# A change to a kernel

A Trainium2 kernel in raw Bass. Each change is traced through the code before it is run; then its result is given, and at the end why.

## The inputs

From the reference program:

~~~python
kernel_name = 'mk_prb_d1_jaxref_r4_e74d09'
~~~

The reference program's inputs, by name, type and shape:

~~~text
L0_attn_x: float32 [4, 2048, 256]
L0_attn_Wq: float32 [256, 256]
L0_attn_bq: float32 [256]
L0_attn_Wk: float32 [256, 256]
L0_attn_bk: float32 [256]
L0_attn_Wv: float32 [256, 256]
L0_attn_bv: float32 [256]
L0_attn_Wo: float32 [256, 256]
L0_attn_bo: float32 [256]
L0_ffn_k0: bool [512, 1024]
L0_ffn_k1: bool [1024, 1024]
L0_ffn_k2: bool [1024, 256]
L0_ffn_s0: float32 []
L0_ffn_s1: float32 []
L0_ffn_s2: float32 []
~~~

## The kernel

This version passes the check below. Parts that the changes do not touch are left out, as marked.

~~~python
from contextlib import ExitStack
import numpy as np
import concourse.bass as bass
from concourse import mybir
ALU = mybir.AluOpType
ACT = mybir.ActivationFunctionType
AX = mybir.AxisListType
F32 = mybir.dt.float32
F32R = mybir.dt.float32r
BF16 = mybir.dt.bfloat16
U8 = mybir.dt.uint8
I32 = mybir.dt.int32
P = 128
B, N, D, H = 4, 2048, 256, 16
DH = D // H
T = B * N
G = B * H
F = 1024
C = 512
NC = T // C
CB = N // C
TT = C // P
DT = D // P
FT = F // P
KT = N // P
PARTS = 2
AUG = 3 * DH
ROWS = AUG + PARTS
EPS = 1e-5
PART_BUFS = 4
FFN_WEIGHTS_AT = 4
COLUMNS = [CB // 2 * (r % 2) + r // 2 for r in range(CB)]
HALF = DH // 2
SCALE = 1.0 / float(np.sqrt(np.float32(D)))
SAFE = 40.0
THETA = 10000.0
HEADS = 4
PASSES = G // HEADS
STEPS = HEADS * KT
PBUF = 4
FFN_FROM = 2
PIECES = 4
SUMS = 2 * FT
FIRST, SECOND, THIRD = range(3)
GROUPS = (FT // 2, FT // 2, 1)
GROUPS_PER_PASS = sum(GROUPS)
BURSTS = (2, 1, 2, 2, 1) * 2
ROUNDS = [(KT * j + sum(BURSTS[:n]), BURSTS[n]) for j in range(HEADS) for n in range(len(BURSTS))]
PROJECT_AT = (3 * len(BURSTS) + 1, 3 * len(BURSTS) + 4)
VISITS_PER_ROUND = ((4, 2, 2), (3, 3, 2), (6, 5, 5))
K_LAST = FT - 2
def stage_parts(layer):
    if layer < THIRD:
        return [(0, k, low) for k in range((DT, FT)[layer]) for low in range(2)]
    return [(t, k, low) for ks in (range(K_LAST), range(K_LAST, FT)) for t in range(TT // 2) for k in ks for low in range(2)]
def visits():
    out = []
    for layer in (FIRST, SECOND, THIRD):
        parts = [(layer, group, stage, *part) for group in range(GROUPS[layer]) for stage in range(2) for part in stage_parts(layer)]
        while parts:
            for count in VISITS_PER_ROUND[layer]:
                out.append(parts[:count])
                parts = parts[count:]
    return out
def first_of(layer, stage, part):
    return part == stage_parts(layer)[0]
def last_of(layer, stage, part):
    return part == stage_parts(layer)[-1]
def rounds():
    left, out, ends = visits(), [], []
    for at, (first, count) in enumerate(ROUNDS):
        n = 3 if count == 2 else 0
        out.append(left[:n])
        ends.append([(layer, group) for visit in left[:n] for layer, group, stage, *part in visit
                     if stage == 1 and last_of(layer, stage, tuple(part))])
        left = left[n:]
    assert not left
    return out, ends
VISITS, ENDS = rounds()
def number_of(i, layer, group):
    return GROUPS_PER_PASS * i + sum(GROUPS[:layer]) + group
def ahead(b, r, n):
    return (b, r + n) if r + n < CB else (b + 1, r + n - CB)
def exists(last_batch, r, n):
    return not last_batch or r + n < CB
def prepare(nc, a, w, scratch):
    ctx = ExitStack()
    with ctx:
        def sb(name, shape, dt):
            return ctx.enter_context(nc.sbuf_tensor(name, shape, dt))
        def sem(name):
            return ctx.enter_context(nc.semaphore(name))
# ... lines 93 to 140 left out
        ps_t = ctx.enter_context(nc.psum_tensor("ps_t", [P, DT, C], F32))
        ps_p = ctx.enter_context(nc.psum_tensor("ps_p", [P, 2, 2, C], F32))
        ps_n = ctx.enter_context(nc.psum_tensor("ps_n", [2 * 32, C], F32))
        ps_v = ctx.enter_context(nc.psum_tensor("ps_v", [P, TT // 2, D], F32))
# ... lines 145 to 193 left out
        def here(c):
            return slice((c % CB) * C, (c % CB + 1) * C)
# ... lines 196 to 213 left out
            def store_x(c):
                u = c % 2
                sp.wait_ge(x_split, c + 1)
                sp.dma_start(hi_out[c], x_hi[:, u].bitcast(F32)).then_inc(x_stored[u], 16)
                sp.dma_start(lo_out[c], x_lo[:, u].bitcast(F32)).then_inc(x_stored[u], 16)
            def store_parts(n):
                b, r, j = n // (4 * CB), n // 4 % CB, n % 4
                u = n % PART_BUFS
                sp.wait_ge(parts_ready, n + 1)
                to = q_out[b, j, COLUMNS[r]] if j < 2 else k_out[b, j % 2, r]
                sp.dma_start(to, parts[:, u].bitcast(F32)).then_inc(parts_stored[u], 16)
# ... lines 225 to 247 left out
            def load_x(c):
                act.dma_start(x_chunk[:, c % 2], x_c[c]).then_inc(chunk_loaded[c % 2], 16)
            def deviation(c):
                u = c % 2
                act.wait_ge(var_ready, c + 1)
                nc.scalar.activation(std[:, u], moments[:, u, :, 1], ACT.Sqrt, bias=eps[:, 0:1]).then_inc(std_ready, 1)
            def normalise(c):
                u = c % 2
                act.wait_ge(ln_ready, c + 1)
                if c >= 2:
                    act.wait_ge(xn_turned, c - 1)
                for t in range(TT):
                    last = nc.scalar.activation(xn[:, u, t], x_chunk[:, u, t], ACT.Identity,
                                                bias=shift_ln[:, u, t:t + 1], scale=rstd[:, u, t:t + 1])
                last.then_inc(xn_ready, 1)
                if c + 2 < NC:
                    act.wait_ge(xn_ready, c + 1)
                    load_x(c + 2)
            def high(c):
                u = c % 2
                act.wait_ge(xn_turned, c + 1)
                if c >= 2:
                    act.wait_ge(x_stored[u], 32 * (c // 2))
                nc.scalar.activation(x_hi[:, u].rearrange("p k n -> p (k n)"), ps_t[:].rearrange("p k n -> p (k n)"),
                                     ACT.Copy).then_inc(x_high, 1)
            def part(n):
                c, j, u = n // 4, n % 4, n % PART_BUFS
                act.wait_ge(turn_done, n + 1)
                if j == 0 and c >= 2:
                    act.wait_ge(norm_done, c - 1)
                nc.scalar.activation(square[:, c % 2, j], turned[:, n % 3], ACT.Square).then_inc(square_ready, 1)
                if n >= PART_BUFS:
                    act.wait_ge(parts_stored[u], 16 * (n // PART_BUFS))
                nc.scalar.activation(parts[:, u, 0], turned[:, n % 3], ACT.Copy).then_inc(part_high, 1)
            def values(c, half):
                u = c % 2
                act.wait_ge(v_done, 2 * c + half + 1)
                if c >= 2 and half == 0:
                    act.wait_ge(v_stored[u], 16 * (c // 2))
                t = slice(half * TT // 2, (half + 1) * TT // 2)
                nc.scalar.activation(v_sb[:, u, :, t].rearrange("p h t d -> p t h d"), ps_v[:].rearrange("p t (h d) -> p t h d", d=DH),
                                     ACT.Copy).then_inc(v_ready, 1)
            def ffn_weights(r):
                if r == 0:
                    act.wait_ge(d0_ready, 1)
                    act.wait_ge(signs_ready, 1)
                    act.wait_ge(ffn_loaded, 16 * 6)
                if r < DT:
                    nc.scalar.activation(w["w0"][:, r], d0[:, r], ACT.Copy, scale=sign[:, 0:1])
                nc.scalar.activation(w["w1"][:, r], k1[:, r], ACT.Identity, bias=sign_n[:, 1:2], scale=sign2[:, 1:2])
                nc.scalar.activation(w["w2"][:, r], k2[:, r], ACT.Identity, bias=minus_one[:, 0:1], scale=2.0)
# ... lines 299 to 328 left out
        def _(pe):
            def turn(c):
                u = c % 2
                pe.wait_ge(xn_ready, c + 1)
                if c > 0:
                    pe.wait_ge(x_split, c)
                for t in range(TT):
                    for k in range(DT):
                        last = nc.tensor.transpose(ps_t[:, k, t * P:(t + 1) * P], xn[:, u, t, k * P:(k + 1) * P], ident[:])
                last.then_inc(xn_turned, 1)
            def project(n):
                c, of = n // 2, n % 2
                u = c % 2
                if n == 0:
                    pe.wait_ge(w_split, 1)
                if of == 0:
                    pe.wait_ge(x_split, c + 1)
                if n >= 2:
                    pe.wait_ge(products_ready, 2 * n - 2)
                for m in range(2):
                    for k in range(DT):
                        w_hi, w_lo = wqk_hi[:, of, k, m], wqk_lo[:, of, k, m]
                        to = ps_p[:, n % 2, m]
                        nc.tensor.matmul(to, w_hi, x_hi[:, u, k], start=(k == 0), stop=False)
                        nc.tensor.matmul(to, w_hi, x_lo[:, u, k], start=False, stop=False)
                        last = nc.tensor.matmul(to, w_lo, x_hi[:, u, k], start=False, stop=(k == DT - 1))
                last.then_inc(proj_ready, 1)
            def values(c, half):
                u = c % 2
                if 2 * c + half > 0:
                    pe.wait_ge(v_ready, 2 * c + half)
                for n in range(TT // 2):
                    t = half * TT // 2 + n
                    at = slice(t * P, (t + 1) * P)
                    for k in range(DT):
                        nc.tensor.matmul(ps_v[:, n], x_hi[:, u, k, at], wv_hi[:, k], start=(k == 0), stop=False)
                        nc.tensor.matmul(ps_v[:, n], x_hi[:, u, k, at], wv_lo[:, k], start=False, stop=False)
                        last = nc.tensor.matmul(ps_v[:, n], x_lo[:, u, k, at], wv_hi[:, k], start=False, stop=(k == DT - 1))
                last.then_inc(v_done, 1)
            def lengths(c):
                pe.wait_ge(square_ready, 4 * c + 4)
                if c == 0:
                    pe.wait_ge(consts_ready, 1)
                else:
                    pe.wait_ge(norm_used, c)
                for j in range(4):
                    rows = slice(32 * (j // 2), 32 * (j // 2 + 1))
                    last = nc.tensor.matmul(ps_n[rows], per_head[:], square[:, c % 2, j], start=(j % 2 == 0), stop=(j % 2 == 1))
                last.then_inc(norm_done, 1)
# ... lines 378 to 389 left out
            pe.wait_ge(worst_ready, 1)
            nc.tensor.transpose(ps_t[0:1, 0, 0:P], worst[:], ident[:]).then_inc(worst_turned, 1)
            pe.wait_ge(bound_ready, 1)
            nc.tensor.matmul(ps_t[0:G, 1, 0:1], ones[:], bound[:], start=True, stop=True).then_inc(bound_spread, 1)
        @block.gpsimd
        def _(pool):
# ... lines 396 to 401 left out
            def low(n):
                pool.wait_ge(part_high, n + 1)
                p = parts[:, n % PART_BUFS]
                nc.gpsimd.tensor_tensor(p[:, 1], turned[:, n % 3], p[:, 0].bitcast(F32), ALU.subtract).then_inc(parts_ready, 1)
            for n in range(4 * NC):
                u = n % 2
                pool.wait_ge(products_ready, n + 1)
                if n >= 3:
                    pool.wait_ge(parts_ready, n - 2)
                nc.gpsimd.tensor_tensor(turned[:, n % 3], by_cos[:, u], by_sin[:, u], ALU.add if n % 2 else ALU.subtract).then_inc(turn_done, 1)
                if n > 0:
                    low(n - 1)
            low(4 * NC - 1)
        @block.vector
        def _(dve):
            steps = [0]
            def done(ins, on=None):
                steps[0] += 1
                ins.then_inc(bound_step, 1)
                dve.wait_ge(bound_step, steps[0])
            def sums(c):
                u = c % 2
                dve.wait_ge(chunk_loaded[u], 16 * (c // 2 + 1))
                for t in range(TT):
                    last = nc.vector.bn_stats(stats[:, u, t], x_chunk[:, u, t])
                last.then_inc(stat_done, 1)
                dve.wait_ge(stat_done, c + 1)
                for t in range(TT):
                    last = nc.vector.bn_aggr(moments[:, u, t], stats[:, u, t])
                last.then_inc(var_ready, 1)
            def factors(c):
                u = c % 2
                dve.wait_ge(std_ready, c + 1)
                nc.vector.reciprocal(rstd[:, u], std[:, u]).then_inc(rstd_done, 1)
                dve.wait_ge(rstd_done, c + 1)
                nc.vector.scalar_tensor_tensor(out=shift_ln[:, u], in0=moments[:, u, :, 0], scalar=-1.0, in1=rstd[:, u],
                                               op0=ALU.mult, op1=ALU.mult).then_inc(ln_ready, 1)
            def products(n):
                c, pair, out, u = n // 4, n // 2, n % 2, n % 2
                if out == 0:
                    dve.wait_ge(proj_ready, pair + 1)
                if n >= 2:
                    dve.wait_ge(turn_done, n - 1)
                of = pair % 2
                nc.vector.scalar_tensor_tensor(out=by_cos[:, u], in0=ps_p[:, of, out], scalar=bqk[:, of, out:out + 1], in1=cos[:, here(c)],
                                               op0=ALU.add, op1=ALU.mult)
                nc.vector.scalar_tensor_tensor(out=by_sin[:, u], in0=ps_p[:, of, 1 - out], scalar=bqk[:, of, 1 - out:2 - out], in1=sin[:, here(c)],
                                               op0=ALU.add, op1=ALU.mult).then_inc(products_ready, 1)
            def low(c):
                u = c % 2
                dve.wait_ge(x_high, c + 1)
                nc.vector.tensor_tensor(x_lo[:, u].rearrange("p k n -> p (k n)"), ps_t[:].rearrange("p k n -> p (k n)"),
                                        x_hi[:, u].rearrange("p k n -> p (k n)").bitcast(F32), ALU.subtract).then_inc(x_split, 1)
            def keep_norms(c):
                dve.wait_ge(norm_done, c + 1)
                if c > 0:
                    dve.wait_ge(norm_used, c)
                nc.vector.tensor_tensor(norms[0:2 * 32], norms[0:2 * 32], ps_n[:], ALU.max).then_inc(norm_used, 1)
            def bound_scores():
                dve.wait_ge(norm_used, NC)
                nc.vector.tensor_reduce(worst[:], norms[:], AX.X, ALU.max).then_inc(worst_ready, 1)
                dve.wait_ge(worst_turned, 1)
                done(nc.vector.tensor_copy(worst_row[:], ps_t[0:1, 0, 0:P]))
                done(nc.vector.tensor_tensor(prod[:], worst_row[:, 0:32], worst_row[:, 32:2 * 32], ALU.mult))
                nc.vector.tensor_reduce(bound2[:], prod[:], AX.X, ALU.max).then_inc(bound2_ready, 1)
                dve.wait_ge(bound2_ready, 1)
                nc.vector.tensor_scalar(w["loose"][:], bound2[:], (SAFE / SCALE) ** 2, 0.0, ALU.is_le, ALU.is_equal).then_inc(fill_ready, 1)
            def spread_bound():
                dve.wait_ge(bound_spread, 1)
                done(nc.vector.tensor_scalar(bcol[:], ps_t[0:G, 1, 0:1], -1.0, None, ALU.mult))
                dve.wait_ge(fill_stored, 16)
                nc.vector.tensor_scalar(fill[:], fill[:].bitcast(F32), bcol[:, 0:1], None, ALU.add).then_inc(fill_ready, 1)
            nc.vector.memset(eps[:], EPS)
            nc.vector.memset(minus_one[:], -1.0)
# ... lines 476 to 518 left out
def maxima(nc, w, scratch):
    ctx = ExitStack()
    with ctx:
        def sb(name, shape, dt):
            return ctx.enter_context(nc.sbuf_tensor(name, shape, dt))
        def sem(name):
            return ctx.enter_context(nc.semaphore(name))
# ... lines 526 to 529 left out
        ps = ctx.enter_context(nc.psum_tensor("ps_max", [P, 2, N], F32))
# ... lines 531 to 539 left out
        def _(sp):
            loose = sp.value_load(w["loose"][0:1, 0:1], min_val=0, max_val=1)
            with sp.If(loose > 0):
                with sp.Fori(0, G) as g:
                    sp.wait_ge(scores_ready, KT * g + KT)
                    k_head, q_head = heads_of(scratch)
                    sp.dma_start(k_rows[0:2 * DH, :].bitcast(F32), k_head[g]).then_inc(rows_loaded, 16)
                    sp.dma_start(k_rows[2 * DH:AUG, :].bitcast(F32), k_head[g, 0:2]).then_inc(rows_loaded, 16)
                    sp.dma_start(q_rows[0:DH, :].bitcast(F32), q_head[g, 0:2]).then_inc(rows_loaded, 16)
                    sp.dma_start(q_rows[DH:2 * DH, :].bitcast(F32), q_head[g, 0:2]).then_inc(rows_loaded, 16)
                    sp.dma_start(q_rows[2 * DH:AUG, :].bitcast(F32), q_head[g, 2:4]).then_inc(rows_loaded, 16)
                    sp.wait_ge(shift_ready, g + 1)
                    for n in range(PARTS):
# ... lines 553 to 555 left out
        def _(pe):
            loose = pe.value_load(w["loose"][0:1, 0:1], min_val=0, max_val=1)
            with pe.If(loose > 0):
                pe.sem_inc(scores_ready, KT)
                with pe.Fori(0, G) as g:
                    pe.wait_ge(rows_loaded, 16 * 5 * g + 16 * 5)
                    for t in range(KT):
                        pe.wait_ge(scores_used, KT * g + (t + 1))
                        for c in range(CB):
                            last = nc.tensor.matmul(ps[:, t % 2, c * C:(c + 1) * C], q_rows[:, t * P:(t + 1) * P],
                                                    k_rows[:, c * C:(c + 1) * C], start=True, stop=True)
                        last.then_inc(scores_ready, 1)
                pe.wait_ge(scores_used, KT * G + 2)
        @block.vector
        def _(dve):
            loose = dve.value_load(w["loose"][0:1, 0:1], min_val=0, max_val=1)
            with dve.If(loose > 0):
                dve.sem_inc(scores_used, 2)
                dve.sem_inc(shift_stored, 16 * PARTS)
                with dve.Fori(0, G) as g:
                    for t in range(KT):
                        dve.wait_ge(scores_ready, KT * g + (KT + t + 1))
                        nc.vector.tensor_reduce(least[:, t:t + 1], ps[:, t % 2], AX.X, ALU.max, negate=True).then_inc(scores_used, 1)
                    dve.wait_ge(scores_used, KT * g + (KT + 2))
                    dve.wait_ge(shift_stored, 16 * PARTS * g + 16 * PARTS)
                    nc.vector.tensor_copy(parts[:, 0], least[:]).then_inc(split_step, 1)
                    dve.wait_ge(split_step, g + 1)
                    nc.vector.tensor_tensor(parts[:, 1], least[:], parts[:, 0].bitcast(F32), ALU.subtract).then_inc(shift_ready, 1)
GROUP_ROWS = P // 2
LOADS = 2 * (2 + 4)
def heads_of(scratch):
    return (scratch[name].rearrange("am (g e) n -> g am e n", e=HALF) for name in ("k", "q"))
def load_rows(sp, scratch, g, q_rows, k_rows, loaded):
# ... lines 589 to 591 left out
    for w in range(2):
        at = GROUP_ROWS * w
        here = slice(w * N // 2, (w + 1) * N // 2)
        sp.dma_start(k_rows[at:at + 2 * DH, :].bitcast(F32), k_head[g]).then_inc(loaded, 16)
        sp.dma_start(k_rows[at + 2 * DH:at + AUG, :].bitcast(F32), k_head[g, 0:2]).then_inc(loaded, 16)
        sp.dma_start(q_flat[at:at + DH].bitcast(F32), q_head[g, 0:2, :, here]).then_inc(loaded, 16)
        sp.dma_start(q_flat[at + DH:at + 2 * DH].bitcast(F32), q_head[g, 0:2, :, here]).then_inc(loaded, 16)
        sp.dma_start(q_flat[at + 2 * DH:at + AUG].bitcast(F32), q_head[g, 2:4, :, here]).then_inc(loaded, 16)
        sp.dma_start(q_flat[at + AUG:at + ROWS].bitcast(F32), shift[g, w]).then_inc(loaded, 16)
def attend(nc, a, w, scratch, out):
    ctx = ExitStack()
    with ctx:
        def sb(name, shape, dt):
            return ctx.enter_context(nc.sbuf_tensor(name, shape, dt))
        def sem(name):
            return ctx.enter_context(nc.semaphore(name))
        k_rows = sb("k_rows", [P, 2, N], F32R)
        q_rows = sb("q_rows", [P, 2, CB // 2, C], F32R)
        v_ones = sb("v_ones", [P, 2, KT, 2 * DH], F32)
        probs = sb("probs", [P, PBUF, N], F32)
        heads = sb("heads", [P, 2, C], F32)
        sums = sb("sums", [P, 2, C], F32)
        raw = sb("raw", [P, 2, C], F32)
# ... lines 615 to 620 left out
        rest = sb("rest_sum", [P, TT, D], F32)
        bo = sb("bo", [P, D], F32)
        wo = sb("wo", [P, DT, D], F32)
        bv = sb("bv", [P, DT], F32)
        headsT = sb("headsT", [P, DT, C], F32)
        y = sb("y", [P, TT, D], F32)
        bv_wide = y[:, 0].rearrange("p (k n) -> p k n", k=DT)
        last_headsT = probs[:, :, 0:DT * C].rearrange("p r (k n) -> p r k n", k=DT)
        last_y = probs[:, :, DT * C:DT * C + TT * D].rearrange("p r (t d) -> p r t d", t=TT)
        ps_s = ctx.enter_context(nc.psum_tensor("ps_s", [P, 2, 2, C], F32))
        ps_o = ctx.enter_context(nc.psum_tensor("ps_o", [P, C], F32))
        ps_f = ctx.enter_context(nc.psum_tensor("ps_f", [P, 2, C], F32))
        ps_y = ctx.enter_context(nc.psum_tensor("ps_y", [P, TT // 2, D], F32))
        rows_loaded = [sem(f"rows_loaded{u}") for u in range(2)]
        v_loaded = [sem(f"v_loaded{u}") for u in range(2)]
        consts_loaded = sem("out_consts_loaded")
        xT_loaded = sem("xT_loaded")
        x_loaded = sem("x_loaded")
        y_loaded = sem("y_loaded")
        last_loaded = [sem(f"last_loaded{r}") for r in range(CB)]
        bv_spread = sem("bv_spread")
        bias_made = sem("bias_made")
        bias_ready = sem("bias_ready")
        rows_set = sem("rows_set")
        ones_set = sem("ones_set")
        turn_begun = sem("turn_begun")
        scores_ready = sem("scores_ready")
        probs_ready = sem("probs_ready")
        pv_done = sem("pv_done")
        raw_ready = sem("raw_ready")
        tail_begun = sem("tail_begun")
        sums_spread = sem("sums_spread")
        sums_inverted = sem("sums_inverted")
        heads_ready = sem("heads_ready")
        heads_stored = [sem(f"heads_stored{u}") for u in range(2)]
        stage_done = sem("stage_done")
        group_done = sem("group_done")
        part_ready = sem("part_ready")
        projected = sem("projected")
        projected_used = sem("projected_used")
        high_ready = sem("high_ready")
        group_used = sem("group_used")
        rest_ready = sem("rest_ready")
        rest_stored = sem("rest_stored")
        y_stored = sem("y_stored")
        last_done = sem("last_done")
        last_ready = sem("last_ready")
        v_src = scratch["v"]
        out_rows = scratch["heads"].rearrange("(g d) n -> g d n", d=DH)
        hi_src, lo_src = (scratch[name].rearrange("c (k p) n -> c p k n", p=P) for name in ("xn_hi", "xn_lo"))
        x_src = a["x"].rearrange("b (r t p) d -> b r p t d", p=P, t=TT)
        rest_out = scratch["rest"].rearrange("(b r t p) d -> b r p t d", b=B, p=P, t=TT)
        heads_src = scratch["heads"].rearrange("(b k p) (r n) -> b r p k n", b=B, p=P, n=C)
        y_out = out.rearrange("b (r t p) d -> b r p t d", p=P, t=TT)
        block = ctx.enter_context(nc.Block())
        @block.sync
        def _(sp):
            def load_head(g, u):
                load_rows(sp, scratch, g, q_rows[:, u], k_rows[:, u], rows_loaded[u])
            def load_v(g, u):
                sp.dma_start(v_ones[:, u, :, 0:DH], v_src[g]).then_inc(v_loaded[u], 16)
            def load_x(i):
                sp.dma_start(xT_hi[:].bitcast(F32), hi_src[i]).then_inc(xT_loaded, 16)
                sp.dma_start(xT_lo[:].bitcast(F32), lo_src[i]).then_inc(xT_loaded, 16)
            def store_head(i, j):
                u = j % 2
                sp.wait_ge(heads_ready, HEADS * i + (j + 1))
                for c in range(CB):
                    sp.dma_start(out_rows[HEADS * i + j, :, c * C:(c + 1) * C], heads[32 * c:32 * c + DH, u]).then_inc(heads_stored[u], 16)
            def one_pass(b, r, last):
                i = CB * b + r
                projects = b > 0
                sp.wait_ge(rest_stored, 16 * i + 16)
                sp.sem_inc(turn_begun, 1)
                sp.dma_start(rest[:], x_src[b, r]).then_inc(x_loaded, 16)
                if projects:
                    for u in range(2):
                        sp.wait_ge(heads_stored[u], 2 * 16 * CB * CB * b + 16 * CB)
                        sp.sem_inc(turn_begun, 1)
                    sp.wait_ge(y_stored, 16 * i - 16 * (CB - 1))
                    sp.sem_inc(turn_begun, 1)
                    sp.dma_start(headsT[:], heads_src[b - 1, r]).then_inc(y_loaded, 16)
                    sp.dma_start(y[:], rest_out[b - 1, r]).then_inc(y_loaded, 16)
                for j in range(HEADS):
                    u = j % 2
                    if not last or j < 2:
                        sp.wait_ge(scores_ready, 2 * STEPS * i + 2 * KT * (j + 1))
                        load_head(HEADS * i + (j + 2), u)
                        sp.wait_ge(pv_done, STEPS * i + (KT * (j + 1) + PBUF))
                        sp.sem_inc(turn_begun, 1)
                        load_v(HEADS * i + (j + 2), u)
                    if j >= 1:
                        store_head(i, j - 1)
                    if j == 1 and not last:
                        sp.wait_ge(group_done, number_of(i, SECOND, 0))
                        sp.sem_inc(turn_begun, 1)
                        load_x(i + 1)
                    if j == 2 and projects:
                        sp.wait_ge(projected_used, 2 * (i - CB) + 2)
                        sp.sem_inc(turn_begun, 1)
                        sp.dma_start(y_out[b - 1, r], y[:]).then_inc(y_stored, 16)
                sp.wait_ge(group_used, 2 * number_of(i + 1, FIRST, 0))
                sp.sem_inc(turn_begun, 1)
                sp.dma_start(rest_out[b, r], rest[:]).then_inc(rest_stored, 16)
                store_head(i, HEADS - 1)
            sp.wait_ge(rows_set, 1)
            load_head(0, 0)
            sp.dma_start(bo[:], a["bo"].rearrange("(o n) -> o n", o=1).broadcast_to([P, D])).then_inc(consts_loaded, 16)
            sp.dma_start(bv[:], a["bv"].rearrange("(k p) -> p k", p=P), allow_slow_non_contiguous=True).then_inc(consts_loaded, 16)
            sp.dma_start(wo[:], a["Wo"].rearrange("(k p) n -> p k n", p=P)).then_inc(consts_loaded, 16)
            load_v(0, 0)
            load_x(0)
            load_head(1, 1)
            load_v(1, 1)
            sp.sem_inc(rest_stored, 16)
            sp.sem_inc(y_stored, 16)
            sp.sem_inc(heads_stored[0], 16 * CB)
            sp.sem_inc(heads_stored[1], 16 * CB)
            for b in range(B):
                for r in range(CB):
                    one_pass(b, r, b == B - 1 and r == CB - 1)
            sp.wait_ge(rest_stored, 16 * (PASSES + 1))
            for u in range(2):
                sp.wait_ge(heads_stored[u], 16 * CB * (G // 2 + 1))
# ... lines 745 to 747 left out
            for r in range(CB):
                sp.wait_ge(last_ready, TT * (r + 1))
                sp.dma_start(y_out[B - 1, r], last_y[:, r]).then_inc(y_stored, 16)
            sp.wait_ge(y_stored, 16 * (NC + 1))
        @block.scalar
        def _(act):
            def exponentials(i, s):
                for half in range(2):
                    act.wait_ge(scores_ready, 2 * STEPS * i + (2 * s + half + 1))
                    if half == 0:
                        act.wait_ge(pv_done, STEPS * i + (s + 1))
                    nc.scalar.activation(probs[:, s % PBUF, half * 2 * C:(half + 1) * 2 * C],
                                         ps_s[:, half].rearrange("p c n -> p (c n)"), ACT.Exp, scale=SCALE).then_inc(probs_ready, 1)
            for i in range(PASSES):
                for s in range(STEPS):
                    exponentials(i, s)
        @block.tensor
        def _(pe):
            def scores(i, s, half):
                j, t = s // KT, s % KT
                u = j % 2
                if t == 0 and half == 0:
                    pe.wait_ge(rows_loaded[u], 16 * LOADS * 2 * i + 16 * LOADS * (j // 2 + 1))
                pe.wait_ge(probs_ready, 2 * STEPS * i + (2 * s + half + 1))
                for w in range(2):
                    rows = slice(GROUP_ROWS * w, GROUP_ROWS * w + ROWS)
                    last = nc.tensor.matmul(ps_s[:, half, w], k_rows[rows, u, t * P:(t + 1) * P],
                                            q_rows[rows, u, half], start=True, stop=True)
                last.then_inc(scores_ready, 1)
            def weigh(i, s):
                j, t = s // KT, s % KT
                u = j % 2
                if t == 0 and s == 0:
                    pe.wait_ge(ones_set, 1)
                if t == 0:
                    pe.wait_ge(v_loaded[u], 32 * i + 16 * (j // 2 + 1))
                    pe.wait_ge(raw_ready, HEADS * i + (j + 2))
                pe.wait_ge(probs_ready, 2 * STEPS * i + (2 * s + 4))
                for c in range(CB):
                    last = nc.tensor.matmul(ps_o[32 * c:32 * c + 2 * DH], v_ones[:, u, t], probs[:, s % PBUF, c * C:(c + 1) * C],
                                            start=(t == 0), stop=(t == KT - 1))
                last.then_inc(pv_done, 1)
            def beside(i, layer, group, stage, t, k, low):
                number = number_of(i, layer, group)
                first, final = first_of(layer, stage, (t, k, low)), last_of(layer, stage, (t, k, low))
                if first and stage == 1:
                    pe.wait_ge(stage_done, number + 1)
                if first and stage == 0:
                    if layer == FIRST and group == 0:
                        pe.wait_ge(xT_loaded, 32 * (i + 1))
                    if number > 0:
                        pe.wait_ge(group_used, 2 * number - 1)
                if layer > FIRST and group == 0 and stage == 0 and t == 0 and low == 0:
                    if k == 0:
                        pe.wait_ge(part_ready, SUMS * i + FT * layer - 2)
                    elif k == K_LAST:
                        pe.wait_ge(part_ready, SUMS * i + FT * layer)
                for half in range(2):
                    if half == 1 and first and stage == 0 and number > 0:
                        pe.wait_ge(group_used, 2 * number)
                    rows = slice(GROUP_ROWS * half, GROUP_ROWS * (half + 1))
                    bank = half ^ stage
                    if layer == THIRD:
                        out = TT // 2 * bank + t
                        to, lhs, rhs = ps_f[:, bank, t * D:(t + 1) * D], (h2_hi, h2_lo)[low][rows, k, out * P:(out + 1) * P], w2[rows, k]
                    else:
                        out = 2 * group + bank
                        to, on = ps_f[:, bank], slice(out * P, (out + 1) * P)
                        lhs = (w0, w1)[layer][rows, k, on]
                        rhs = ((xT_hi, xT_lo), (h1_hi, h1_lo))[layer][low][rows, k]
                    last = nc.tensor.matmul(to, lhs, rhs, start=first and stage == 0, stop=final and stage == 1)
                if final:
                    last.then_inc(stage_done if stage == 0 else group_done, 1)
            def project(i, half):
                number = 2 * (i - CB) + half
                pe.wait_ge(y_loaded, 32 * i - 32 * (CB - 1))
                if number == 0:
                    pe.wait_ge(bias_ready, 1)
                else:
                    pe.wait_ge(projected_used, number)
                for n in range(TT // 2):
                    t = TT // 2 * half + n
                    for k in range(DT):
                        last = nc.tensor.matmul(ps_y[:, n], headsT[:, k, t * P:(t + 1) * P], wo[:, k], start=(k == 0), stop=(k == DT - 1))
                last.then_inc(projected, 1)
            def one_pass(i, projects, last=False):
                for n, (first, count) in enumerate(ROUNDS):
                    for m in range(2 * count):
                        ahead_by = first + FFN_FROM + m // 2
                        if ahead_by < STEPS or not last:
                            scores(i, ahead_by, m % 2)
                        visit = m if count == 2 else m - 1
                        if 0 <= visit < len(VISITS[n]):
                            for part in VISITS[n][visit]:
                                beside(i, *part)
                    if projects and n in PROJECT_AT:
                        project(i, PROJECT_AT.index(n))
                    for m in range(count):
                        weigh(i, first + m)
            w0, w1, w2 = w["w0"], w["w1"], w["w2"]
            pe.sem_inc(pv_done, PBUF)
            for s in range(FFN_FROM):
                scores(0, s, 0)
                scores(0, s, 1)
            pe.wait_ge(consts_loaded, 48)
            pe.wait_ge(bv_spread, 1)
            for k in range(DT):
                last = nc.tensor.matmul(ps_y[:, 0], bv_wide[:, k], wo[:, k], start=(k == 0), stop=(k == DT - 1))
            last.then_inc(bias_made, 1)
            for i in range(PASSES):
                one_pass(i, i >= CB, last=i == PASSES - 1)
            pe.wait_ge(group_used, 2 * number_of(PASSES, FIRST, 0))
            pe.wait_ge(projected_used, 2 * (PASSES - CB))
            pe.wait_ge(raw_ready, G + 2)
            for r in range(CB):
                pe.wait_ge(last_loaded[r], 32)
                for t in range(TT):
                    if r > 0:
                        pe.wait_ge(last_ready, TT * (r - 1) + t + 1)
                    bank = (ps_f[:, 0, 0:D], ps_f[:, 1, 0:D], ps_y[:, 0], ps_o[:, 0:D])[t]
                    for k in range(DT):
                        last = nc.tensor.matmul(bank, last_headsT[:, r, k, t * P:(t + 1) * P], wo[:, k], start=(k == 0), stop=(k == DT - 1))
                    last.then_inc(last_done, 1)
        @block.gpsimd
        def _(pool):
            nc.gpsimd.memset(v_ones[:, :, :, DH:2 * DH], 1.0).then_inc(ones_set, 1)
            pool.sem_inc(probs_ready, 2)
            pool.wait_ge(bias_ready, 1)
            def one_pass(i):
                for j in range(HEADS):
                    u = j % 2
                    if j == 0:
                        pool.wait_ge(x_loaded, 16 * i + 16)
                        for t in range(TT):
                            add = nc.gpsimd.tensor_tensor(rest[:, t], rest[:, t], bo[:], ALU.add)
                        add.then_inc(rest_ready, 1)
                    pool.wait_ge(sums_inverted, PIECES * HEADS * i + PIECES * (j + 1))
                    nc.gpsimd.tensor_tensor(heads[:, u], heads[:, u], sums[:, u], ALU.mult).then_inc(heads_ready, 1)
            for i in range(PASSES):
                one_pass(i)
        @block.vector
        def _(dve):
            def finish(i, j):
                u = j % 2
                dve.wait_ge(heads_stored[u], 32 * CB * i + 16 * CB * (j // 2 + 1))
                dve.wait_ge(pv_done, STEPS * i + (KT * (j + 1) + PBUF))
                nc.vector.tensor_copy(heads[:, u], ps_o[:]).then_inc(raw_ready, 1)
                dve.wait_ge(raw_ready, HEADS * i + (j + 3))
                dve.sem_inc(tail_begun, 1)
                nc.vector.stream_shuffle(sums[:, u], heads[:, u], [DH] * 32).then_inc(sums_spread, 1)
            def invert(i, j, piece):
                at = sums[:, j % 2, piece * (C // PIECES):(piece + 1) * (C // PIECES)]
                dve.wait_ge(sums_spread, HEADS * i + (j + 1))
                nc.vector.reciprocal(at, at).then_inc(sums_inverted, 1)
            def take(i, layer, group):
                number = number_of(i, layer, group)
                done = SUMS * i + FT * layer + 2 * group
                dve.wait_ge(group_done, number + 1)
                if layer == THIRD:
                    dve.wait_ge(rest_ready, i + 1)
                    for bank in range(2):
                        to = rest[:, TT // 2 * bank:TT // 2 * (bank + 1)].rearrange("p t d -> p (t d)")
                        nc.vector.scalar_tensor_tensor(out=to, in0=ps_f[:, bank], scalar=w["scale"][:, 0:1], in1=to,
                                                       op0=ALU.mult, op1=ALU.add).then_inc(group_used, 1)
                    return
                if done > 0:
                    dve.wait_ge(part_ready, done)
                for bank in range(2):
                    nc.vector.tensor_copy(raw[:, bank], ps_f[:, bank]).then_inc(group_used, 1)
            def split(i, layer, group, bank):
                n = 2 * group + bank
                done = SUMS * i + FT * layer + n
                hi, lo = ((h1_hi, h1_lo), (h2_hi, h2_lo))[layer]
                hi, lo = hi[:, n], lo[:, n]
                dve.wait_ge(group_used, 2 * number_of(i, layer, group) + bank + 1)
                nc.vector.tensor_scalar(hi, raw[:, bank], 0.0, None, ALU.max).then_inc(high_ready, 1)
                dve.wait_ge(high_ready, done + 1)
                nc.vector.scalar_tensor_tensor(out=lo, in0=raw[:, bank], scalar=0.0, in1=hi.bitcast(F32),
                                               op0=ALU.max, op1=ALU.subtract).then_inc(part_ready, 1)
            def take_projected(i, half):
                dve.wait_ge(y_loaded, 32 * i - 32 * (CB - 1))
                dve.wait_ge(projected, 2 * (i - CB) + half + 1)
                pair = y[:, TT // 2 * half:TT // 2 * (half + 1)].rearrange("p t d -> p (t d)")
                nc.vector.tensor_tensor(pair, ps_y[:].rearrange("p t d -> p (t d)"), pair, ALU.add).then_inc(projected_used, 1)
            def one_pass(i, projects, last=False):
                for n, (first, count) in enumerate(ROUNDS):
                    j, ended = first // KT, first + count
                    for layer, group in ENDS[n]:
                        take(i, layer, group)
                    if ended % KT == 0:
                        finish(i, j)
                    for layer, group in ENDS[n]:
                        if layer < THIRD:
                            split(i, layer, group, 0)
                            split(i, layer, group, 1)
                    if projects and n in PROJECT_AT:
                        take_projected(i, PROJECT_AT.index(n))
                    piece = n % (len(ROUNDS) // HEADS)
                    if HEADS * i + j > 0 and piece < PIECES:
                        invert(*((i, j - 1) if j > 0 else (i - 1, HEADS - 1)), piece)
            nc.vector.memset(k_rows[:].bitcast(F32), 1.0).then_inc(rows_set, 1)
            dve.sem_inc(raw_ready, 2)
            dve.wait_ge(consts_loaded, 48)
            for k in range(DT):
                last = nc.vector.tensor_copy(bv_wide[:, k], bv[:, k:k + 1].broadcast_to([P, P]))
            last.then_inc(bv_spread, 1)
            dve.wait_ge(bias_made, 1)
            nc.vector.tensor_tensor(bo[:], bo[:], ps_y[:, 0], ALU.add).then_inc(bias_ready, 1)
            for i in range(PASSES):
                one_pass(i, i >= CB, last=i == PASSES - 1)
            for piece in range(PIECES):
                invert(PASSES - 1, HEADS - 1, piece)
            for r in range(CB):
                for t in range(TT):
                    bank = (ps_f[:, 0, 0:D], ps_f[:, 1, 0:D], ps_y[:, 0], ps_o[:, 0:D])[t]
                    dve.wait_ge(last_done, TT * r + t + 1)
                    nc.vector.tensor_tensor(last_y[:, r, t], bank, last_y[:, r, t], ALU.add).then_inc(last_ready, 1)
def layer(nc, a, out):
    def dram(name, shape, dt):
        return nc.dram_tensor(name, shape, dt, kind="Internal").ap()
    scratch = {
        "q": dram("q_parts", [2 * PARTS, G * HALF, N], F32),
        "k": dram("k_parts", [2 * PARTS, G * HALF, N], F32),
        "v": dram("v_heads", [G, P, KT, DH], F32),
        "xn_hi": dram("xn_hi_d", [NC, D, C], F32),
        "xn_lo": dram("xn_lo_d", [NC, D, C], F32),
        "shift": dram("row_shift", [PARTS, G, N], F32),
        "heads": dram("heads_t", [G * DH, N], F32),
        "rest": dram("rest_sum_d", [T, D], F32),
    }
    with ExitStack() as ctx:
        w = {
            "w0": ctx.enter_context(nc.sbuf_tensor("ffn_w0", [P, DT, F], F32R)),
            "w1": ctx.enter_context(nc.sbuf_tensor("ffn_w1", [P, FT, F], F32R)),
            "w2": ctx.enter_context(nc.sbuf_tensor("ffn_w2", [P, FT, D], F32R)),
            "scale": ctx.enter_context(nc.sbuf_tensor("ffn_scale", [P, 1], F32)),
            "loose": ctx.enter_context(nc.sbuf_tensor("loose", [1, 1], I32)),
        }
        prepare(nc, a, w, scratch)
        maxima(nc, w, scratch)
        attend(nc, a, w, scratch, out)
def tables():
    inv = np.float32(1.0) / np.float32(THETA) ** (np.arange(0, DH, 2, dtype=np.float32) / np.float32(DH))
    angle = np.arange(N, dtype=np.float32)[None, :] * inv.astype(np.float32)[:, None]
    half = P // H
    cos, sin = (np.tile(of(angle), (P // half, 1)).astype(np.float32) for of in (np.cos, np.sin))
    same = (np.arange(P)[:, None] // half == np.arange(32)[None, :] // (32 // H)).astype(np.float32)
    return {"cos": cos, "sin": sin, "ident": np.eye(P, dtype=np.float32), "per_head": same}
INPUTS = {"x": "L0_attn_x", "Wq": "L0_attn_Wq", "bq": "L0_attn_bq", "Wk": "L0_attn_Wk", "bk": "L0_attn_bk", "Wv": "L0_attn_Wv",
          "bv": "L0_attn_bv", "Wo": "L0_attn_Wo", "bo": "L0_attn_bo", "k0": "L0_ffn_k0", "k1": "L0_ffn_k1", "k2": "L0_ffn_k2",
          "s0": "L0_ffn_s0", "s1": "L0_ffn_s1", "s2": "L0_ffn_s2"}
def kernel(**inputs):
# ... lines 1000 to 1010 left out
    for name, x in arrays.items():
        args[name[3:]] = nc.dram_tensor(name, x.shape, mybir.dt.from_np(x.dtype), kind="ExternalInput").ap()
    out = nc.dram_tensor("out_y", (B, N, D), F32, kind="ExternalOutput").ap()
# ... lines 1014 to 1017 left out
~~~

## The check

Each version is built for the chip and then run in the instruction-level simulator with its race detector on. The run must end, and the outputs must be finite and agree with the reference within bounds. A version can fail by a data race, a semaphore race, a deadlock, NaN or inf, wrong values, a read of memory that it has not written, or a refusal by the build. The simulator fills memory that was never written with NaN and refuses most reads of bytes that still belong to an earlier tile.

## Change 1, to the kernel above

~~~diff
--- before.py
+++ after.py
@@ -46,7 +46,7 @@
 GROUPS_PER_PASS = sum(GROUPS)
 BURSTS = (2, 1, 2, 2, 1) * 2
 ROUNDS = [(KT * j + sum(BURSTS[:n]), BURSTS[n]) for j in range(HEADS) for n in range(len(BURSTS))]
-PROJECT_AT = (3 * len(BURSTS) + 1, 3 * len(BURSTS) + 4)
+PROJECT_AT = 4 * len(BURSTS) - 1
 VISITS_PER_ROUND = ((4, 2, 2), (3, 3, 2), (6, 5, 5))
 K_LAST = FT - 2
 def stage_parts(layer):
@@ -78,7 +78,7 @@
     return out, ends
 VISITS, ENDS = rounds()
 def number_of(i, layer, group):
-    return GROUPS_PER_PASS * i + sum(GROUPS[:layer]) + group
+    return GROUPS_PER_PASS * i + max(0, i - CB) + sum(GROUPS[:layer]) + group
 def ahead(b, r, n):
     return (b, r + n) if r + n < CB else (b + 1, r + n - CB)
 def exists(last_batch, r, n):
@@ -628,9 +628,8 @@
         last_headsT = probs[:, :, 0:DT * C].rearrange("p r (k n) -> p r k n", k=DT)
         last_y = probs[:, :, DT * C:DT * C + TT * D].rearrange("p r (t d) -> p r t d", t=TT)
         ps_s = ctx.enter_context(nc.psum_tensor("ps_s", [P, 2, 2, C], F32))
-        ps_o = ctx.enter_context(nc.psum_tensor("ps_o", [P, C], F32))
+        ps_o = ctx.enter_context(nc.psum_tensor("ps_o", [P, 2, C], F32))
         ps_f = ctx.enter_context(nc.psum_tensor("ps_f", [P, 2, C], F32))
-        ps_y = ctx.enter_context(nc.psum_tensor("ps_y", [P, TT // 2, D], F32))
         rows_loaded = [sem(f"rows_loaded{u}") for u in range(2)]
         v_loaded = [sem(f"v_loaded{u}") for u in range(2)]
         consts_loaded = sem("out_consts_loaded")
@@ -656,8 +655,7 @@
         stage_done = sem("stage_done")
         group_done = sem("group_done")
         part_ready = sem("part_ready")
-        projected = sem("projected")
-        projected_used = sem("projected_used")
+        half_kept = sem("half_kept")
         high_ready = sem("high_ready")
         group_used = sem("group_used")
         rest_ready = sem("rest_ready")
@@ -715,11 +713,10 @@
                         sp.wait_ge(group_done, number_of(i, SECOND, 0))
                         sp.sem_inc(turn_begun, 1)
                         load_x(i + 1)
-                    if j == 2 and projects:
-                        sp.wait_ge(projected_used, 2 * (i - CB) + 2)
-                        sp.sem_inc(turn_begun, 1)
-                        sp.dma_start(y_out[b - 1, r], y[:]).then_inc(y_stored, 16)
                 sp.wait_ge(group_used, 2 * number_of(i + 1, FIRST, 0))
+                if projects:
+                    sp.sem_inc(turn_begun, 1)
+                    sp.dma_start(y_out[b - 1, r], y[:]).then_inc(y_stored, 16)
                 sp.sem_inc(turn_begun, 1)
                 sp.dma_start(rest_out[b, r], rest[:]).then_inc(rest_stored, 16)
                 store_head(i, HEADS - 1)
@@ -783,18 +780,21 @@
                     pe.wait_ge(v_loaded[u], 32 * i + 16 * (j // 2 + 1))
                     pe.wait_ge(raw_ready, HEADS * i + (j + 2))
                 pe.wait_ge(probs_ready, 2 * STEPS * i + (2 * s + 4))
-                for c in range(CB):
-                    last = nc.tensor.matmul(ps_o[32 * c:32 * c + 2 * DH], v_ones[:, u, t], probs[:, s % PBUF, c * C:(c + 1) * C],
-                                            start=(t == 0), stop=(t == KT - 1))
+                for half in range(2):
+                    rows = slice(GROUP_ROWS * half, GROUP_ROWS * (half + 1))
+                    for c in range(CB):
+                        last = nc.tensor.matmul(ps_o[32 * c:32 * c + 2 * DH, half], v_ones[rows, u, t],
+                                                probs[rows, s % PBUF, c * C:(c + 1) * C], start=(t == 0), stop=(t == KT - 1))
                 last.then_inc(pv_done, 1)
             def beside(i, layer, group, stage, t, k, low):
                 number = number_of(i, layer, group)
                 first, final = first_of(layer, stage, (t, k, low)), last_of(layer, stage, (t, k, low))
                 if first and stage == 1:
-                    pe.wait_ge(stage_done, number + 1)
+                    pe.wait_ge(stage_done, number - max(0, i - CB) + 1)
                 if first and stage == 0:
                     if layer == FIRST and group == 0:
                         pe.wait_ge(xT_loaded, 32 * (i + 1))
+                    pe.wait_ge(bias_ready, 1)
                     if number > 0:
                         pe.wait_ge(group_used, 2 * number - 1)
                 if layer > FIRST and group == 0 and stage == 0 and t == 0 and low == 0:
@@ -818,18 +818,17 @@
                     last = nc.tensor.matmul(to, lhs, rhs, start=first and stage == 0, stop=final and stage == 1)
                 if final:
                     last.then_inc(stage_done if stage == 0 else group_done, 1)
-            def project(i, half):
-                number = 2 * (i - CB) + half
+            def project(i):
+                number = number_of(i, THIRD, 1)
                 pe.wait_ge(y_loaded, 32 * i - 32 * (CB - 1))
-                if number == 0:
-                    pe.wait_ge(bias_ready, 1)
-                else:
-                    pe.wait_ge(projected_used, number)
-                for n in range(TT // 2):
-                    t = TT // 2 * half + n
+                for t in range(TT):
+                    half, n = t // 2, t % 2
+                    if n == 0:
+                        pe.wait_ge(group_used, 2 * number - 1 + half)
                     for k in range(DT):
-                        last = nc.tensor.matmul(ps_y[:, n], headsT[:, k, t * P:(t + 1) * P], wo[:, k], start=(k == 0), stop=(k == DT - 1))
-                last.then_inc(projected, 1)
+                        last = nc.tensor.matmul(ps_f[:, half, n * D:(n + 1) * D], headsT[:, k, t * P:(t + 1) * P], wo[:, k],
+                                                start=(k == 0), stop=(k == DT - 1))
+                last.then_inc(group_done, 1)
             def one_pass(i, projects, last=False):
                 for n, (first, count) in enumerate(ROUNDS):
                     for m in range(2 * count):
@@ -840,8 +839,8 @@
                         if 0 <= visit < len(VISITS[n]):
                             for part in VISITS[n][visit]:
                                 beside(i, *part)
-                    if projects and n in PROJECT_AT:
-                        project(i, PROJECT_AT.index(n))
+                    if projects and n == PROJECT_AT:
+                        project(i)
                     for m in range(count):
                         weigh(i, first + m)
             w0, w1, w2 = w["w0"], w["w1"], w["w2"]
@@ -852,19 +851,18 @@
             pe.wait_ge(consts_loaded, 48)
             pe.wait_ge(bv_spread, 1)
             for k in range(DT):
-                last = nc.tensor.matmul(ps_y[:, 0], bv_wide[:, k], wo[:, k], start=(k == 0), stop=(k == DT - 1))
+                last = nc.tensor.matmul(ps_f[:, 0, 0:D], bv_wide[:, k], wo[:, k], start=(k == 0), stop=(k == DT - 1))
             last.then_inc(bias_made, 1)
             for i in range(PASSES):
                 one_pass(i, i >= CB, last=i == PASSES - 1)
             pe.wait_ge(group_used, 2 * number_of(PASSES, FIRST, 0))
-            pe.wait_ge(projected_used, 2 * (PASSES - CB))
             pe.wait_ge(raw_ready, G + 2)
             for r in range(CB):
                 pe.wait_ge(last_loaded[r], 32)
                 for t in range(TT):
                     if r > 0:
                         pe.wait_ge(last_ready, TT * (r - 1) + t + 1)
-                    bank = (ps_f[:, 0, 0:D], ps_f[:, 1, 0:D], ps_y[:, 0], ps_o[:, 0:D])[t]
+                    bank = (ps_f if t < 2 else ps_o)[:, t % 2, 0:D]
                     for k in range(DT):
                         last = nc.tensor.matmul(bank, last_headsT[:, r, k, t * P:(t + 1) * P], wo[:, k], start=(k == 0), stop=(k == DT - 1))
                     last.then_inc(last_done, 1)
@@ -891,7 +889,9 @@
                 u = j % 2
                 dve.wait_ge(heads_stored[u], 32 * CB * i + 16 * CB * (j // 2 + 1))
                 dve.wait_ge(pv_done, STEPS * i + (KT * (j + 1) + PBUF))
-                nc.vector.tensor_copy(heads[:, u], ps_o[:]).then_inc(raw_ready, 1)
+                nc.vector.tensor_copy(heads[:, u], ps_o[:, 0]).then_inc(half_kept, 1)
+                dve.wait_ge(half_kept, HEADS * i + j + 1)
+                nc.vector.tensor_tensor(heads[:, u], heads[:, u], ps_o[:, 1], ALU.add).then_inc(raw_ready, 1)
                 dve.wait_ge(raw_ready, HEADS * i + (j + 3))
                 dve.sem_inc(tail_begun, 1)
                 nc.vector.stream_shuffle(sums[:, u], heads[:, u], [DH] * 32).then_inc(sums_spread, 1)
@@ -924,11 +924,12 @@
                 dve.wait_ge(high_ready, done + 1)
                 nc.vector.scalar_tensor_tensor(out=lo, in0=raw[:, bank], scalar=0.0, in1=hi.bitcast(F32),
                                                op0=ALU.max, op1=ALU.subtract).then_inc(part_ready, 1)
-            def take_projected(i, half):
+            def take_projected(i):
                 dve.wait_ge(y_loaded, 32 * i - 32 * (CB - 1))
-                dve.wait_ge(projected, 2 * (i - CB) + half + 1)
-                pair = y[:, TT // 2 * half:TT // 2 * (half + 1)].rearrange("p t d -> p (t d)")
-                nc.vector.tensor_tensor(pair, ps_y[:].rearrange("p t d -> p (t d)"), pair, ALU.add).then_inc(projected_used, 1)
+                dve.wait_ge(group_done, number_of(i, THIRD, 1) + 1)
+                for half in range(2):
+                    pair = y[:, TT // 2 * half:TT // 2 * (half + 1)].rearrange("p t d -> p (t d)")
+                    nc.vector.tensor_tensor(pair, ps_f[:, half], pair, ALU.add).then_inc(group_used, 1)
             def one_pass(i, projects, last=False):
                 for n, (first, count) in enumerate(ROUNDS):
                     j, ended = first // KT, first + count
@@ -940,8 +941,8 @@
                         if layer < THIRD:
                             split(i, layer, group, 0)
                             split(i, layer, group, 1)
-                    if projects and n in PROJECT_AT:
-                        take_projected(i, PROJECT_AT.index(n))
+                    if projects and n == PROJECT_AT:
+                        take_projected(i)
                     piece = n % (len(ROUNDS) // HEADS)
                     if HEADS * i + j > 0 and piece < PIECES:
                         invert(*((i, j - 1) if j > 0 else (i - 1, HEADS - 1)), piece)
@@ -952,14 +953,14 @@
                 last = nc.vector.tensor_copy(bv_wide[:, k], bv[:, k:k + 1].broadcast_to([P, P]))
             last.then_inc(bv_spread, 1)
             dve.wait_ge(bias_made, 1)
-            nc.vector.tensor_tensor(bo[:], bo[:], ps_y[:, 0], ALU.add).then_inc(bias_ready, 1)
+            nc.vector.tensor_tensor(bo[:], bo[:], ps_f[:, 0, 0:D], ALU.add).then_inc(bias_ready, 1)
             for i in range(PASSES):
                 one_pass(i, i >= CB, last=i == PASSES - 1)
             for piece in range(PIECES):
                 invert(PASSES - 1, HEADS - 1, piece)
             for r in range(CB):
                 for t in range(TT):
-                    bank = (ps_f[:, 0, 0:D], ps_f[:, 1, 0:D], ps_y[:, 0], ps_o[:, 0:D])[t]
+                    bank = (ps_f if t < 2 else ps_o)[:, t % 2, 0:D]
                     dve.wait_ge(last_done, TT * r + t + 1)
                     nc.vector.tensor_tensor(last_y[:, r, t], bank, last_y[:, r, t], ALU.add).then_inc(last_ready, 1)
 def layer(nc, a, out):
~~~

### Trace

1. The hunks, in the diff's order.
 - `PROJECT_AT` becomes one number, `4 * len(BURSTS) - 1`.
 - `number_of` gains `max(0, i - CB)`.
 - `ps_o` grows to `[P, 2, C]`; `ps_y` goes.
 - Semaphores `projected` and `projected_used` go; `half_kept` comes.
 - The sync engine's store of `y` moves from j == 2 to the end of the pass, behind `group_used`.
 - `weigh` runs two 64-row halves into two banks of `ps_o`.
 - `beside` corrects its `stage_done` count and waits on `bias_ready`.
 - `project` writes all four tiles into `ps_f` and increments `group_done`.
 - The bias matmul and the closing projections use `ps_f` and `ps_o`.
 - `finish` copies bank 0, then adds bank 1.
 - `take_projected` reads `ps_f` and increments `group_used` twice; the bias add reads `ps_f`.

2. PSUM space in `attend`: `ps_s` takes 2 x 2 x 2 KiB = 4 banks, `ps_o` 2 and `ps_f` 2. That is 8 of 8, against 4 + 1 + 2 + 1 before. It fits, and each `[half]` slice is exactly one bank.

3. Round numbers. `BURSTS` has ten entries, so there are 40 rounds and `PROJECT_AT` = 39. Visits exist only where count == 2. FIRST has 4 x 2 x 4 = 32 parts (4 rounds at 8 each), SECOND has 4 x 2 x 16 = 128 (16 rounds), THIRD has 64 (4 rounds at 16 each). That uses all 24 such rounds. The last count-2 round in each ten is index 8, so THIRD ends in round 38. Projecting in round 39 therefore follows every FFN group of the pass.

4. Group numbering. FIRST starts at 0 for pass 0, 36 for pass 4, 46 for pass 5 and 144 = 135 + 9 + 0 + 0 for none of them; this last value needs redoing in step 5. The project of pass 4 is `number_of(4, THIRD, 1)` = 36 + 8 + 1 = 45, one before 46, so numbers are dense.

5. Correction: pass 15 starts at 135 + 11 = 146, its project is 155, and `number_of(16, FIRST, 0)` = 144 + 12 = 156. The real total is 16 x 9 + 12 = 156 groups. The end wait of 312 on `group_used` equals the increments made.

6. Does `stage_done` keep its own count? `project` increments only `group_done`. In pass 5, FIRST group 0, the wait is 46 - 1 + 1 = 46; stage-0 ends so far are 5 x 9 + 1 = 46. In pass 15, THIRD: number 154, wait 154 - 11 + 1 = 144 = 16 x 9. Exact.

7. Can `project` overwrite `ps_f` before THIRD is read? In pass 4 the waits are `2 * number - 1 + half` = 89 for bank 0 and 90 for bank 1. Group 44's `take` brings the count to 89 after bank 0 and 90 after bank 1. Next, pass 5's first group waits for 91 and 92, which are the two increments by `take_projected`. Both banks are guarded in both directions.

8. In `project`, n = 0 and n = 1 share a bank with two `start` matmuls. The first pair has finished accumulating when the second's `start` clears the bits; the data stays, and the second writes other columns. The Trainium skill's PSUM page says that only bits are cleared, so columns 0:256 survive. `take_projected` waits for `group_done` 46 in pass 4, set by the last matmul; matmuls complete in program order.

9. The bias. PE writes `ps_f[:, 0, 0:D]`, increments `bias_made`, and DVE reads it and increments `bias_ready`. Would `beside(0, FIRST, 0, ...)` overwrite it? Number is 0, so no `group_used` wait applies, but `pe.wait_ge(bias_ready, 1)` sits outside that test. DVE reaches the bias add before its first pass and needs only `bias_made`, which PE issues before its passes. No cycle.

10. `weigh`. Half 0 reads partitions 0:64 of `v_ones` and `probs`, half 1 reads 64:128, both operands on the same partitions. The outputs are 32-partition column tiles at 32c. Different row tiles of one tiling mode must not write one bank and quadrant at once: half 0 always goes to bank 0 and half 1 to bank 1, for every t. `start` at t == 0 clears only its own bank and quadrant, so the four c do not disturb one another. Stationary is [64, 32], moving [64, 512], output 512 fp32: one bank. The array consists of 32x32 sub-arrays, so the tile position (64h, 32c) is expressible; whether the builder accepts fp32 in that shape is not printed, but nothing shown forbids it.

11. `pv_done` is on the last of eight matmuls. The tensor engine page says matmuls end in program order even across row tiles, so one increment covers all; ACT's reuse of `probs` stays guarded, and counts per step remain one.

12. `finish`. DVE copies `ps_o[:, 0]`, increments `half_kept`, waits `HEADS * i + j + 1` (1 for the first, 64 for the last), then adds `ps_o[:, 1]` in place. One PSUM and one SBUF input is legal. `raw_ready` is incremented once, by the add, so `weigh` of the next head waits for both banks' reads: head 1 waits for 3 = 2 + 1. The shuffle waits for 3 as well. All 128 partitions of both banks are written by c = 0..3. Row 32c + DH carries the sum of ones over both halves, so the denominator is still complete.

13. Deadlock around round 39. PE: `project` needs `group_used` from DVE round 38, which needs PE round 38 and `rest_ready`. DVE round 39 runs `finish(i, 3)` first, waiting for PE's last `weigh`, which follows `project`; `project` needs nothing from DVE round 39. `y_loaded` comes from the start of the pass. `finish(i, 3)` also needs head 1 stored, issued by sync at j == 2. The chain advances.

14. The sync engine. Its `group_used` wait, 2 x 46 = 92 in pass 4, now includes both projected adds, so the `y` store reads finished data. In pass 5, `y_stored` is awaited at 80 - 48 = 32: 16 seeded plus 16 from pass 4. The `headsT` reload is behind that 92 too, so the earlier matmul reads are over. `store_head(i, 3)` comes later and waits for inversions in DVE's next pass; those need `xT`, loaded at j == 1, and nothing from the sync steps after it. In pass 3 the wait is 2 x 36, with no project, as it should be.

15. Remaining users of `number_of`: sync's `group_done` at `number_of(i, SECOND, 0)` means all FIRST groups ended, right in the new count. `split` waits `2 * number + bank + 1`, which matches `take`. `part_ready` and `high_ready` use `SUMS * i` and receive nothing from the projection.

16. The closing projections. t = 0, 1 use `ps_f` banks 0, 1 and t = 2, 3 use `ps_o` banks 0, 1, on both PE and DVE. PE waits for `group_used` 312 and `raw_ready` G + 2 = 66 before them, so earlier reads are over; for r > 0 `last_ready` guards each bank. The removed `projected_used` wait is contained in 312. `y_stored` ends at 16 x (1 + 12 + 4) = 272 = 16 x 17.

17. Lines 615 to 620 and 745 to 747 are left out; no verdict is drawn from them. Printed users of the removed names are all replaced.

18. Weighing: no count, bank or operand fails. The riskiest new access is `project` overwriting `ps_f` in the FFN's own rotation, closed by `pe.wait_ge(group_used, 2 * number - 1 + half)`. The residual risk is the fp32 64-row by 32-column tile. The forecast is a pass.

Verdict before the run: it passes the check (chance of passing: 84 in 100).

### Result

The version passed the check.

## Why change 1 passed

A near version deadlocked:

~~~text
DeadlockException: Deadlock detected!
simulate(): machine quiescent with 41 timeline(s) still parked — deadlock:
  core 0 I-17320: parked on SemWait { wait: SyncWait { sync_type: semaphore, id: 181, ant_name: Some("stage_done"), wait_mode: sem_ge_imm, wait_value: Some(47), wait_reg: None }, receive_overhead_ns: 29 }
  core 0 I-33610: parked on SemWait { wait: SyncWait { sync_type: semaphore, id: 177, ant_name: Some("sums_inverted"), wait_mode: sem_ge_imm, wait_value: Some(80), wait_reg: None }, receive_overhead_ns: 35 }
~~~

From that version to this one:

~~~diff
--- before.py
+++ after.py
@@ -791,5 +791,5 @@
                 first, final = first_of(layer, stage, (t, k, low)), last_of(layer, stage, (t, k, low))
                 if first and stage == 1:
-                    pe.wait_ge(stage_done, number + 1)
+                    pe.wait_ge(stage_done, number - max(0, i - CB) + 1)
                 if first and stage == 0:
                     if layer == FIRST and group == 0:
~~~

The place most easily broken is the count that `stage_done` keeps once the projection joins the group numbering. `number_of` now adds `max(0, i - CB)`, because each projection increments `group_done` once and `group_used` twice. `project` never increments `stage_done`; only `last.then_inc(stage_done if stage == 0 else group_done, 1)` in `beside` does, once per FFN group. The line that keeps it right is `pe.wait_ge(stage_done, number - max(0, i - CB) + 1)`.

The near version waited for `number + 1`. In pass 5, FIRST group 0, `number` is 45 + 1 = 46, so PE waited for 47. Five passes of 9 stage-0 ends plus this group's own give 46, and the next end lies behind that wait on the same PE queue. The message shows exactly this: `stage_done` with `wait_value` 47. The other wait shown, `sums_inverted` 80 = 16 x 4 + 16, is likely Pool's for head 3 of pass 4. DVE makes those inversions in pass 5, after `take` waits for the group that PE could not finish.

The rule comes from the code: a threshold must count only the increments its own semaphore receives. The `ps_f` reuse is closed by `pe.wait_ge(group_used, 2 * number - 1 + half)`.

The trace in hindsight. The forecast was right. Step 6 decided it: 46 - 1 + 1 = 46 in pass 5, and 154 - 11 + 1 = 144 in pass 15, both recounted. The near version's 47 confirms that arithmetic.

Step 9, "needs only `bias_made`": DVE also waits for `consts_loaded` 48 before the bias add; no cycle arises.

Step 14, "need `xT`, loaded at j == 1, and nothing from the sync steps after it": PE's next-pass rounds also use the k, q and v rows that sync loads at j == 2, still ahead of `store_head(i, HEADS - 1)`.

Step 4's 144 was replaced by step 5's 156. The doubt in steps 10 and 18 about the fp32 64-by-32 tile is settled for the build and simulator; a chip run is not run.

To carry over. When a new kind of work joins a shared group number, recount every semaphore threshold derived from that number, and subtract the new work wherever it does not increment that semaphore.
